# Image and text tokens through deformable sampling, windowed attention and spline layers

A Trainium2 kernel in raw Bass, and a series of changes to it. Each change is traced through the code, then its result is given.

The kernel runs phase by phase, with one instruction stream per engine and hand-placed semaphores between them. In `spline_phase`, layer 1 goes over 16 pairs of 328 token columns, each in eight blocks `j` through a ring of four `f` buffers, and layer 2 goes over 41 groups of 128 tokens. The scalar engine makes positions, folds and squares, the vector engine forms the spline values and selects them by interval, and the tensor engine multiplies the high and low parts with the split weights. `share` lays layer 2 buffers over layer 1 buffers: the spare group over `w_low`, `w2` over `w_high`, and `f_high` and `f_rest` over `f`. `f_used`, raised once per block by the last matmul that reads it, tells the other engines when those bytes are free.

## The inputs

The reference program's inputs, by name, type and shape:

~~~text
x: float32 [32, 3, 96, 96]
x_txt: int32 [32, 128]
L0_tok_stem_w: float32 [96, 3, 4, 4]
L0_tok_stem_b: float32 [96]
L0_tok_bn1_g: float32 [96]
L0_tok_bn1_b: float32 [96]
L0_tok_bn1_m: float32 [96]
L0_tok_bn1_v: float32 [96]
L0_tok_off_w: float32 [32, 96, 4, 4]
L0_tok_off_b: float32 [32]
L0_tok_dcn_w: float32 [192, 96, 4, 4]
L0_tok_dcn_b: float32 [192]
L0_tok_bn2_g: float32 [192]
L0_tok_bn2_b: float32 [192]
L0_tok_bn2_m: float32 [192]
L0_tok_bn2_v: float32 [192]
L0_txt_weight: float32 [50257, 192]
L0_attn_Wq: float32 [192, 192]
L0_attn_bq: float32 [192]
L0_attn_Wk: float32 [192, 192]
L0_attn_bk: float32 [192]
L0_attn_Wv: float32 [192, 192]
L0_attn_bv: float32 [192]
L0_attn_Wo: float32 [192, 192]
L0_attn_bo: float32 [192]
L0_ffn_w1: float32 [512, 192, 16]
L0_ffn_w2: float32 [192, 512, 16]
~~~

## The kernel

This version passes the check below. Parts that the changes do not touch are left out, as marked.

~~~python
from contextlib import ExitStack
import concourse.bass as bass
from concourse import mybir
ALU = mybir.AluOpType
ACT = mybir.ActivationFunctionType
F32 = mybir.dt.float32
F32R = mybir.dt.float32r
BF16 = mybir.dt.bfloat16
I32 = mybir.dt.int32
AX_X = mybir.AxisListType.X
P = 128
B = 32
D = 192
D0, D1 = 128, 64
C1 = 96
K = 4
TAPS = K * K
HS = 24
PIX = HS * HS
HO = 6
VIS = HO * HO
TXT = 128
TOK = VIS + TXT
ROWS = TOK // 2
PAIRS = B // 2
PT = 2 * TOK
ALL = B * TOK
SAMPLES = TAPS * VIS
PATCH = 3 * TAPS
ROWC = 5
PIXC = ROWC * HS
NPIXC = -(-HS // ROWC)
PADPIX = NPIXC * PIXC
LASTPIX = PIX - (NPIXC - 1) * PIXC
HEADS, DH = 12, 16
HG = HEADS // 4
KPAD = 96
HID = 512
NCP = 16
EPS = 1e-5
SLOPE = 0.01
QMAX = 127.0
MAGIC = 12582912.0
NEG = -1.0e30
SPL_SCALE = 13.0 / 32.0
SPL_BIAS = (4.0 * 13.0 / 8.0 + 3.0) / 4.0 - 0.5
VT = B * VIS // P
OT = ALL // P
class Step:
    def __init__(self, engine, sem, base=0):
        self.engine, self.sem, self.base, self.n = engine, sem, base, 0
    def mark(self, ins):
        ins.then_inc(self.sem, 1)
        self.n += 1
        return self.n
    def after(self, n):
        self.engine.wait_ge(self.sem, self.base + n)
    def run(self, ins):
        self.after(self.mark(ins))
def memories(nc, stack):
    def sb(name, shape, dt=F32):
        return stack.enter_context(nc.sbuf_tensor(name, shape, dt))
    def ps(name, shape):
        return stack.enter_context(nc.psum_tensor(name, shape, F32))
    def sem(name):
        return stack.enter_context(nc.semaphore(name))
    return sb, ps, sem
def share(nc, stack, *groups):
    found = []
    for g, group in enumerate(groups):
        with ExitStack() as own:
            keep = stack if g == len(groups) - 1 else own
            found.append([keep.enter_context(nc.sbuf_tensor(name, shape, dt)) for name, shape, dt in group])
    return found
# ... lines 75 to 87 left out
def stem_phase(nc, patches, stem_w, cvec, hT_all, pix_scr, txt_idx, table, txt_scr):
    with ExitStack() as stack:
# ... lines 90 to 129 left out
            def results_out(t, u):
                sp.wait_ge(stem_read, 2 * (4 * t + u) + 2)
                sp.dma_start(pix_scr[bass.ds(4 * t + u, 1), :, :].rearrange("b p n -> p (b n)"),
                             by_pixel[u][0:PIXC, :]).then_inc(pixel_out[u], 16)
                sp.wait_ge(q_done, 4 * t + u + 1)
                sp.dma_start(txt_scr[bass.ds((4 * t + u) * TXT, TXT), :], quant[u][:, :]).then_inc(txt_out[u], 16)
# ... lines 136 to 171 left out
        def _(dve):
            s = Step(dve, bn)
            dve.wait_ge(vectors_in, 32)
            shift = fold_norm(nc, dve, s, bn_pow, rows, std, inv, half)
            nc.vector.tensor_tensor(w[0:PATCH, :], w[0:PATCH, :], inv[0:PATCH, :], ALU.mult).then_inc(w_ready, 1)
            nc.vector.tensor_copy(w[KPAD:KPAD + 1, :], shift[KPAD:KPAD + 1, :]).then_inc(w_ready, 1)
            def image(t, u, first):
# ... lines 179 to 196 left out
                s.run(nc.vector.tensor_tensor(q[:, :], q[:, :], e[:, :], ALU.subtract))
                nc.vector.tensor_tensor(q[:, :], e[:, :], q[:, :], ALU.add).then_inc(q_done, 1)
            for u in range(4):
                image(0, u, True)
# ... lines 201 to 226 left out
        def _(act):
            def image(t, u, first):
# ... lines 229 to 231 left out
                y = hT_all[0:C1, bass.ds((4 * t + u) * PIX, PIX)].rearrange("p (h n) -> p h n", h=2)
                nc.scalar.activation(y, chan[0:C1, u % 2, :, 0:PIX // 2], ACT.Copy, scale=SLOPE).then_inc(scaled, 1)
                nc.scalar.activation(by_pixel[u][0:PIXC, :], pix[0:PIXC, u % 2, 0:NPIXC * C1], ACT.Copy,
                                     scale=SLOPE).then_inc(scaled, 1)
# ... lines 236 to 240 left out
def offset_phase(nc, off_w, off_vec, grid, hT_all, pos_scr):
    GI = 8
    NG = B // GI
    C2 = 2 * TAPS
    with ExitStack() as stack:
# ... lines 246 to 277 left out
        def _(dve):
            dve.wait_ge(weights_in, 48)
            dve.wait_ge(conv_done, 1)
            nc.vector.scalar_tensor_tensor(pos[:, :], acc[:, 0:GI * VIS], bias[:, 0:1], base[:, :],
                                           ALU.add, ALU.add).then_inc(pos_ready, 1)
def sample_phase(nc, pos_scr, pix_neg, pix_scr, samp_all):
    S2 = SAMPLES // 2
    with ExitStack() as stack:
# ... lines 286 to 305 left out
            def load(b, u):
                sp.dma_start(pos[u][0:PIXC, :], pos_scr[bass.ds(b, 1), :].rearrange("a n -> (a n)")
                             .partition_broadcast(PIXC)).then_inc(pos_in[u], 16)
# ... lines 309 to 316 left out
            def load(b, u):
                pool.dma_start(h[u][0:PIXC, :], pix_scr[bass.ds(b, 1), :, :].rearrange("b p n -> p (b n)")
                               ).then_inc(h_in[u], 16)
# ... lines 320 to 326 left out
        def _(dve):
            def weigh(t, u, first):
# ... lines 329 to 334 left out
                nc.vector.tensor_tensor(wt[0:PIXC, u], dy[u][0:PIXC],
                                        hx[u][0:PIXC, :].rearrange("p (a n) -> p a n", a=1)
                                        .to_broadcast([PIXC, NPIXC, SAMPLES]), ALU.mult).then_inc(weights, 1)
            for u in range(2):
                weigh(0, u, True)
# ... lines 340 to 343 left out
        def _(act):
# ... lines 345 to 355 left out
            def store(t, u):
                act.wait_ge(product, 2 * t + u + 1)
                nc.scalar.activation(
                    samp_all[0:C1, :, bass.ds((2 * t + u) * VIS, VIS)],
                    acc[0:C1, u, :, 0:S2].rearrange("p h (k n) -> p h k n", n=VIS), ACT.Copy).then_inc(stored, 1)
            distances(0, 0, True)
            distances(0, 1, True)
# ... lines 363 to 407 left out
        def _(sp):
            sp.dma_start(rows[:, :, :], vec).then_inc(vectors_in, 16)
            sp.dma_start(w[0:C1, :, :], dcn_w).then_inc(vectors_in, 16)
            for t in range(VT):
                sp.wait_ge(tok_ready, t + 1)
                sp.dma_start(vis_scr[t * P:(t + 1) * P, :], tok[:, t, :]).then_inc(tok_out, 16)
            sp.wait_ge(tok_out, 16 * VT)
        @block.gpsimd
        def _(pool):
            pool.memset(half[:, :], -0.5).then_inc(half_set, 1)
            pool.wait_ge(half_set, 1)
            pool.wait_ge(bn, 1)
            pool.tensor_tensor(inv[:, :], std[:, :], half[:, :], ALU.pow).then_inc(bn_pow, 1)
# ... lines 421 to 465 left out
LN_VAR = 9
LN_STEPS = 16
def attend_phase(nc, a, vis_scr, txt_scr, h_scr, w_raw, w1_in):
    SCALE = DH ** -0.5
    SC = HG * TOK
    NX = 18
    with ExitStack() as stack:
# ... lines 473 to 493 left out
        qh = sb("attend_q_high", [P, HG, PT], F32R)
        q1, k1, k2 = ([sb(f"attend_{k}{u}", [P, HG, PT], F32R) for u in range(2)] for k in ("q1_", "k1_", "k2_"))
        va = [sb(f"attend_v{u}", [P, 4, HEADS, 32]) for u in range(2)]
        mx = sb("attend_max", [P, 2, 4, 32])
# ... lines 498 to 524 left out
        CONSTS = 16 * len(loads)
        X, Q, K_, V = (0, 1), (3, 4, 5), (8, 9, 10), (13, 16)
        Y, SUM, MAX, MIX = (2, 12), (6, 14), (7, 15), (11, 17)
        START = dict(X=(0, 1), Q=(2, 3, 4), K=(5, 6, 7), V=(8, 9), MAX=10)
        SPLIT0, SPLITS = 2 * HG + 1, 2 * HG + 2
        SKIPPED = X + Q + K_ + V + (MAX[1],)
        def use(t, k):
            n = len(START["X"] + START["Q"] + START["K"] + START["V"]) // 2 + NX // 2 * t + k // 2
            if isinstance(t, int):
                n += t == 0 and k == 0
                past = SKIPPED + X[:1] if t == PAIRS else [j for j in SKIPPED if j < k] if t == PAIRS - 1 else []
                n -= sum(j % 2 == k % 2 for j in past)
            return k % 2, n
        def start(k):
            return k % 2, k // 2
        @block.sync
        def _(sp):
# ... lines 542 to 546 left out
            def load(t, u):
                b = bass.ds(2 * t, 2)
                even, odd = x[u][:, 0:4:2, :], x[u][:, 1:4:2, :]
                sp.dma_start(even[0:VIS], vis[:, b, :]).then_inc(x_in[u], 16)
                sp.dma_start(even[VIS:ROWS], txt[0:rest, b, :]).then_inc(x_in[u], 16)
                sp.dma_start(odd[0:ROWS], txt[rest:TXT, b, :]).then_inc(x_in[u], 16)
            def leave(t, u):
                sp.wait_ge(h_ready, 2 * t + 2)
                sp.dma_start(h_scr[bass.ds(t * PT, PT), :].rearrange("(n p) d -> p n d", p=ROWS),
                             h2[u][0:ROWS]).then_inc(h_out[u], 16)
            load(0, 0)
# ... lines 558 to 570 left out
        def _(pool):
# ... lines 572 to 582 left out
            def pair(tt, u):
# ... lines 584 to 588 left out
                pool.tensor_tensor(resid[u][0:ROWS], x[u][0:ROWS],
                                   bo[0:ROWS, :, :].to_broadcast([ROWS, 4, D]), ALU.add).then_inc(resid_ready, 1)
            pair(0, 0)
            pair(0, 1)
# ... lines 593 to 596 left out
        def _(dve):
# ... lines 598 to 602 left out
            def norm_in(tt, u):
                dve.wait_ge(x_in[u], 48 * tt + 48)
                layer_stats(nc, dve, Step(dve, ln, LN_STEPS * (2 * tt + u)), dve_held, x[u], stats, mv, ve)
            def norm_out(tt, u, turned):
                t = 2 * tt + u
                if turned is not None:
                    bank, c = turned
                    dve.wait_ge(filled[bank], c + 1)
                layer_rest(nc, dve, Step(dve, ln, LN_STEPS * t), pow_done, t + 1, x[u], xn, mv, ve, rstd,
                           tmp).then_inc(xn_ready, 1)
            def maximum(a, q):
                n, h = divmod(q, 2)
                dve.wait_ge(by_query, 4 * a + q + 1)
                nc.vector.tensor_reduce(mx[0:ROWS, n, 2 * h:2 * h + 2, 0:HG],
                                        sc[0:ROWS, :, 0:SC].rearrange("p j (g n) -> p j g n", n=TOK),
                                        AX_X, ALU.max).then_inc(maxed, 1)
            def double(a):
                dve.wait_ge(maxed, 4 * a + 4)
                nc.vector.tensor_copy(mx[0:ROWS, :, :, HG:2 * HG], mx[0:ROWS, :, :, 0:HG]).then_inc(doubled, 1)
            def low(at, count, dst, high, factor):
                bank, c = at
                cols = dst.shape[-1]
                dve.wait_ge(split, count)
                nc.vector.scalar_tensor_tensor(dst, high.bitcast(F32), factor, xb[:, bank, 0:cols], ALU.mult,
                                               ALU.add).then_inc(emptied[bank], 1)
            def low_q(u, g, at, count):
                low(at, count, q1[u][:, g, :], qh[:, g, :], minus_low[:, 0:1])
            def low_k(u, g, at, count):
                low(at, count, k2[u][:, g, :], k1[u][:, g, :], -1.0)
            def low_max(at, count):
                low(at, count, mT[:], mh[:], minus_low[:, 1:2])
            def values(u, i, at):
                bank, c = at
                dve.wait_ge(filled[bank], c + 1)
                nc.vector.tensor_copy(va[u][0:ROWS, 2 * i:2 * i + 2, :, 0:DH],
                                      xb[0:ROWS, bank, 0:2 * D].rearrange("p (n h d) -> p n h d", n=2, d=DH)
                                      ).then_inc(emptied[bank], 1)
            def invert(g, at):
                bank, c = at
                dve.wait_ge(emptied[bank], c + 1)
                cols = slice(g * TOK, (g + 1) * TOK)
                nc.vector.reciprocal(rec[:, cols], total[:, cols]).then_inc(inverted, 1)
            def weigh(a, at):
                bank, c = at
                dve.wait_ge(filled[bank], c + 1)
                dve.wait_ge(inverted, HG * a + HG)
                nc.vector.tensor_tensor(oT[:], xb[:, bank, 0:SC].rearrange("p (g n) -> p g n", n=TOK),
                                        rec[:].rearrange("p (g n) -> p g n", n=TOK), ALU.mult).then_inc(emptied[bank], 1)
            def residual(u, i, at):
                bank, c = at
                dve.wait_ge(filled[bank], c + 1)
                nc.vector.tensor_tensor(h2[u][0:ROWS, 2 * i:2 * i + 2, :],
                                        xb[0:ROWS, bank, 0:2 * D].rearrange("p (n d) -> p n d", n=2),
                                        resid[u][0:ROWS, 2 * i:2 * i + 2, :], ALU.add).then_inc(emptied[bank], 1)
                dve.wait_ge(emptied[bank], c + 1)
                dve.sem_inc(h_ready, 1)
# ... lines 659 to 721 left out
        def _(act):
            act.wait_ge(const_in, CONSTS)
            def turned(i, at):
                bank, c = at
                rows = (D0, D1)[i]
                act.wait_ge(filled[bank], c + 1)
                nc.scalar.activation(xT[0:rows, i, :], xb[0:rows, bank, 0:PT], ACT.Copy).then_inc(emptied[bank], 1)
            def high(dst, at):
                bank, c = at
                act.wait_ge(filled[bank], c + 1)
                nc.scalar.activation(dst, xb[:, bank, 0:dst.shape[-1]], ACT.Copy).then_inc(split, 1)
            def sums(at):
                bank, c = at
                act.wait_ge(filled[bank], c + 1)
                nc.scalar.activation(total[:], xb[:, bank, 0:SC], ACT.Copy).then_inc(emptied[bank], 1)
            def expo(a, q):
                c, h = divmod(q, 2)
                act.wait_ge(by_key, 4 * a + q + 1)
                nc.scalar.activation(prT[0:ROWS, c, 6 * h:6 * h + 6, :].rearrange("p (j g) n -> p j (g n)", j=2),
                                     tp[0:ROWS, 2 * h:2 * h + 2, 0:SC], ACT.Exp, scale=SCALE).then_inc(exped, 1)
            def pair(tt, u, more=True):
                t = 2 * tt + u
                v = 1 - u
                for i in range(2):
                    for q in range(4):
                        expo(2 * t + i, q)
                        if i == 0 and more:
# ... lines 749 to 751 left out
                            if q == 2:
                                for g in range(2):
                                    high(qh[:, g, :], use(t, Q[g]))
                    if i == 0 and more:
                        high(qh[:, 2, :], use(t, Q[2]))
                    sums(use(t, SUM[i]))
                    if i == 0 or more:
                        high(mh[:], use(t, MAX[i]))
                    if i == 0 and more:
                        for g in range(HG):
                            high(k1[v][:, g, :], use(t, K_[g]))
            for i in range(2):
                turned(i, start(START["X"][i]))
            for g in range(HG):
                high(qh[:, g, :], start(START["Q"][g]))
            for g in range(HG):
                high(k1[0][:, g, :], start(START["K"][g]))
            high(mh[:], start(START["MAX"]))
            for u in range(2):
                pair(0, u)
# ... lines 772 to 777 left out
        def _(pe):
# ... lines 779 to 781 left out
            def claim(at):
                bank, c = at
                if not (isinstance(c, int) and c == 0):
                    pe.wait_ge(emptied[bank], c)
                return bank
            def read(*at):
                for bank, c in at:
                    pe.wait_ge(emptied[bank], c + 1)
# ... lines 790 to 799 left out
            def project(w, g, at):
                bank = claim(at)
                nc.tensor.matmul(xb[:, bank, 0:PT], w[0:D0, 0, g, :], xT[0:D0, 0, :], start=True, stop=False)
                nc.tensor.matmul(xb[:, bank, 0:PT], w[0:D1 + 1, 1, g, :], xT[0:D1 + 1, 1, :],
                                 start=False, stop=True).then_inc(filled[bank], 1)
            def values(i, at):
# ... lines 806 to 936 left out
def spline_phase(nc, a, h_scr, hid_scr, out, w_raw, w1_in):
    S1 = 6
    W2X = 2 * D0
    MC = HID // P
    HALVES = 8
    RING = 4
    HALF = S1 // 2
    HC = HALF * PT
    C1_ = S1 * PT
    CH = HID // P
    C2_ = 4 * HID
    SPLIT = HID
    L1F, L1U = 2 * HALVES, HALVES
    with ExitStack() as stack:
        sb, ps, sem = memories(nc, stack)
        layer1_low = [("spline1_weights_low", [P, HALVES, HALF * HID], F32R)]
        layer2_spare = ([(f"spline2_f_low{i}", [P, SPLIT], F32R) for i in range(RING)] +
                        [(f"spline2_v_{k}{u}", [P, SPLIT], F32R) for k in ("high", "low") for u in range(2)] +
                        [("spline2_s", [P, C2_], F32)] +
                        [(f"spline2_weights_{k}", [P, 4, CH, D], F32R) for k in ("high", "low")])
        (w_low,), spare = share(nc, stack, layer1_low, layer2_spare)
        f_low, v_high, v_low, s_ = spare[0:4], spare[4:6], spare[6:8], spare[8]
        w2_high, w2_low = spare[9:11]
        (w2,), (w_high,) = share(nc, stack, [("spline2_weights", [P, 4, 4 * CH, D], F32)],
                                 [("spline1_weights_high", [P, HALVES, HALF * HID], F32R)])
        f, f2 = share(nc, stack, [(f"spline1_f{i}", [P, C2_], F32R) for i in range(RING)],
                      [(f"spline2_f_high{i}", [P, SPLIT], F32R) if n == 0 else
                       (f"spline2_f{i}", [P, C2_ - SPLIT], F32) for i in range(RING) for n in range(2)])
        f_high, f_rest = f2[0::2], f2[1::2]
        n_, t_, a_, b_ = ([sb(f"spline_{k}{u}", [P, C2_]) for u in range(2)] for k in ("n", "t", "a", "b"))
        bias1 = sb("spline1_offset", [P, S1])
        bias2 = sb("spline2_offset", [P, 4])
        fold = sb("spline_fold", [P, 3])
        ident = sb("spline1_identity", [P, P])
        minus_half = sb("spline1_half", [P, 4])
        x = sb("spline1_x", [P, 4, D])
        xn = sb("spline1_xn", [P, 4, W2X])
        stats, mv = sb("spline1_stats", [P, 4, 6]), sb("spline1_mv", [P, 4, 2])
        ve, rstd, tmp = (sb(f"spline1_{k}", [P, 4]) for k in ("ve", "rstd", "tmp"))
        hid = [sb(f"spline1_hid{m}", [P, PT]) for m in range(MC)]
        acc = ps("spline1_acc", [P, MC, 512])
        xT = ps("spline1_xT", [P, 2, 512])
        acc2 = ps("spline2_acc", [P, 2, 512])
        S_FREE, W2_FREE, W2_LOW_FREE = (HALVES * (PAIRS - 1) + j for j in (4, 6, 8))
        x2 = [xn[:].rearrange("p n d -> p (n d)")[:, u * HID:(u + 1) * HID].rearrange("p (c n) -> p c n", c=CH)
              for u in range(2)]
        h = [x[:, u, :] for u in range(2)]
        y = [x[:, 2 + u, :] for u in range(2)]
        dve_held, pool_held = sem("spline1_dve_held"), sem("spline1_pool_held")
        const_in, half_set, fold_set = sem("spline_const_in"), sem("spline1_half_set"), sem("spline_fold_set")
        w_high_ready, w_low_ready = sem("spline1_w_high"), sem("spline1_w_low")
        w2_in = [sem(f"spline2_w_in{i}") for i in range(4)]
        w2_high_ready, w2_ready = sem("spline2_w_high"), sem("spline2_w_ready")
        x_in = sem("spline1_x_in")
        ln, pow_done, xn_ready, twice = (sem(f"spline1_{k}") for k in ("ln", "pow", "xn_ready", "twice"))
        xT_ready = sem("spline1_xT_ready")
        s_ready, n_ready, fold_ready, t_ready = (sem(f"spline_{k}") for k in ("s_ready", "n_ready", "fold_ready", "t_ready"))
        a2_ready, b_ready, b2_ready = (sem(f"spline_{k}") for k in ("a2_ready", "b_ready", "b2_ready"))
        outer_ready, inner_ready, v_ready = (sem(f"spline_{k}") for k in ("outer", "inner", "v_ready"))
        high_ready, low_ready = sem("spline_high_ready"), sem("spline_low_ready")
        f_ready, f_used = sem("spline_f_ready"), sem("spline_f_used")
        summed, emptied = sem("spline1_summed"), sem("spline1_emptied")
        hid_out = [sem(f"spline1_hid_out{m}") for m in range(MC)]
        x2_in = [sem(f"spline2_x_in{u}") for u in range(2)]
        h_in = [sem(f"spline2_h_in{u}") for u in range(2)]
        y_ready = sem("spline2_y_ready")
        y_out = [sem(f"spline2_y_out{u}") for u in range(2)]
        block = stack.enter_context(nc.Block())
        @block.sync
        def _(sp):
            sp.dma_start(ident[:], a["identity"]).then_inc(const_in, 16)
            sp.dma_start(bias1[:], a["spline1_bias"]).then_inc(const_in, 16)
            sp.dma_start(bias2[:], a["spline2_bias"]).then_inc(const_in, 16)
            def load(t):
                sp.dma_start(x[0:ROWS], h_scr[bass.ds(t * PT, PT), :].rearrange("(n p) d -> p n d", p=ROWS)
                             ).then_inc(x_in, 16)
            def reload(t):
                sp.wait_ge(xn_ready, t)
                load(t)
            def leave(t):
                for m in range(MC):
                    sp.wait_ge(emptied, MC * t + m + 1)
                    sp.dma_start(hid_scr[:, m, bass.ds(t * PT, PT)], hid[m][:]).then_inc(hid_out[m], 16)
            def load_x(q, u):
                sp.dma_start(x2[u], hid_scr[:, :, bass.ds(q * P, P)]).then_inc(x2_in[u], 16)
            def load_h(q, u):
                sp.dma_start(h[u], h_scr[bass.ds(q * P, P), :]).then_inc(h_in[u], 16)
# ... lines 1024 to 1040 left out
            for i in range(4):
                sp.wait_ge(f_used, HALVES * (PAIRS - 1) + 2 * i + 2)
                sp.dma_start(w2[:, i], a["w2"][:, i]).then_inc(w2_in[i], 16)
            def move_x(q, u):
                sp.wait_ge(s_ready, S1 * PAIRS + 4 * q + 4)
                load_x(q + 2, u)
            def move_h(q, u, more=True):
                sp.wait_ge(y_ready, q + 1)
                sp.dma_start(out[bass.ds(q * P, P), :], y[u]).then_inc(y_out[u], 16)
                if more:
                    load_h(q + 2, u)
# ... lines 1052 to 1076 left out
            def power(t):
                pool.wait_ge(ln, LN_STEPS * t + LN_VAR)
                pool.tensor_tensor(rstd[0:ROWS, :], ve[0:ROWS, :], minus_half[0:ROWS, :], ALU.pow).then_inc(pow_done, 1)
            def double(t):
                pool.wait_ge(xn_ready, t + 1)
                pool.sem_inc(pool_held, 1)
                pool.tensor_copy(xn[0:ROWS, :, D:W2X], xn[0:ROWS, :, D0:D]).then_inc(twice, 1)
# ... lines 1084 to 1089 left out
        def _(dve):
            def norm_in(t):
                dve.wait_ge(x_in, 16 * t + 16)
                layer_stats(nc, dve, Step(dve, ln, LN_STEPS * t), dve_held, x, stats, mv, ve)
            def norm_out(t, first=False):
                if not first:
                    dve.wait_ge(xT_ready, t)
                layer_rest(nc, dve, Step(dve, ln, LN_STEPS * t), pow_done, t + 1, x, xn, mv, ve, rstd,
                           tmp).then_inc(xn_ready, 1)
            def weight_low(j):
                dve.wait_ge(w_high_ready, j + 1)
                nc.vector.tensor_tensor(w_low[:, j, :], w_raw[:, j, :], w_high[:, j, :].bitcast(F32),
                                        ALU.subtract).then_inc(w_low_ready, 1)
            def outer(g, u, cols):
                dve.wait_ge(a2_ready, g + 1)
                nc.vector.scalar_tensor_tensor(a_[u][:, 0:cols], t_[u][:, 0:cols], 2.0, a_[u][:, 0:cols],
                                               ALU.subtract, ALU.mult).then_inc(outer_ready, 1)
            def inner(g, u, cols):
                dve.wait_ge(b2_ready, g + 1)
                nc.vector.scalar_tensor_tensor(b_[u][:, 0:cols], t_[u][:, 0:cols], 1.0, b_[u][:, 0:cols],
                                               ALU.subtract, ALU.mult).then_inc(inner_ready, 1)
            def value(g, u, cols):
                dve.wait_ge(outer_ready, g + 1)
                dve.wait_ge(inner_ready, g + 1)
                nc.vector.tensor_tensor(b_[u][:, 0:cols], b_[u][:, 0:cols], a_[u][:, 0:cols],
                                        ALU.subtract).then_inc(v_ready, 1)
            def low1(k, u):
                dve.wait_ge(high_ready, k + 1)
                nc.vector.tensor_tensor(t_[u][:, 0:C1_].bitcast(F32R), b_[u][:, 0:C1_], a_[u][:, 0:C1_],
                                        ALU.subtract).then_inc(low_ready, 1)
            def low2(q, u):
                dve.wait_ge(high_ready, PAIRS + q + 1)
                nc.vector.tensor_tensor(v_low[u][:], b_[u][:, 0:SPLIT], v_high[u][:].bitcast(F32),
                                        ALU.subtract).then_inc(low_ready, 1)
            def take1(k, u, j, first):
                i, half = divmod(j, 2)
                cols = slice(half * HC, (half + 1) * HC)
                if j == 0:
                    dve.wait_ge(low_ready, k + 1)
                if not (first and j < RING):
                    dve.wait_ge(f_used, HALVES * k + j - RING + 1)
                for part, v in enumerate((a_[u], t_[u])):
                    nc.vector.scalar_tensor_tensor(f[j % RING][:, part * HC:(part + 1) * HC], n_[u][:, cols], MAGIC + i,
                                                   v[:, cols], ALU.is_equal, ALU.mult).then_inc(f_ready, 1)
            def take2(q, u, i):
                if i == 0:
                    dve.wait_ge(low_ready, PAIRS + q + 1)
                dve.wait_ge(f_used, L1U * PAIRS + 4 * q + i - RING + 1)
                for dst, n, v in ((f_high[i], n_[u][:, 0:SPLIT], v_high[u][:].bitcast(F32)),
                                  (f_low[i], n_[u][:, 0:SPLIT], v_low[u][:].bitcast(F32)),
                                  (f_rest[i], n_[u][:, SPLIT:C2_], b_[u][:, SPLIT:C2_])):
                    nc.vector.scalar_tensor_tensor(dst[:], n, MAGIC + i, v, ALU.is_equal, ALU.mult).then_inc(f_ready, 1)
            def tile1(tt, u, first=False, more=True, more2=True):
                k, v = 2 * tt + u, 1 - u
                for j in range(HALVES):
                    take1(k, u, j, first)
                    if first and j < 4:
# ... lines 1147 to 1150 left out
                        if more2:
                            norm_out(k + 2)
                        outer(k + 1, v, C1_ if more else C2_)
                    if j == 6:
                        inner(k + 1, v, C1_ if more else C2_)
                        value(k + 1, v, C1_ if more else C2_)
                if more:
                    low1(k + 1, v)
                else:
                    low2(0, 0)
            def weight2_low(i):
                dve.wait_ge(w2_high_ready, i + 1)
                nc.vector.tensor_tensor(w2_low[:, i], w2[:, i, 0:CH, :], w2_high[:, i].bitcast(F32),
                                        ALU.subtract).then_inc(w2_ready, 1)
            def tile2(tt, u, first=False, more=True, early=False):
                q, v = 2 * tt + u, 1 - u
                take2(q, u, 0)
                if more:
                    outer(PAIRS + q + 1, v, C2_)
                take2(q, u, 1)
                if more:
                    inner(PAIRS + q + 1, v, C2_)
                take2(q, u, 2)
                if more:
                    value(PAIRS + q + 1, v, C2_)
                if first:
                    dve.wait_ge(f_used, W2_LOW_FREE)
                    weight2_low(0)
                take2(q, u, 3)
                if first:
                    for i in range(1, 4):
                        weight2_low(i)
                if more:
                    low2(q + 1, v)
                if not first:
                    leave(tt - 1 if u == 0 else tt, q - 1, v, early)
            def leave(tt, q, u, early):
                dve.wait_ge(f_used, L1U * PAIRS + 4 * q + 4)
                dve.wait_ge(h_in[u], 16 * tt + 16)
                if not early:
                    dve.wait_ge(y_out[u], 16 * tt)
                nc.vector.scalar_tensor_tensor(y[u], acc2[:, u, 0:D], 1.0 / 6.0, h[u], ALU.mult,
                                               ALU.add).then_inc(y_ready, 1)
            norm_in(0)
            norm_out(0, True)
            weight_low(0)
            norm_in(1)
            norm_out(1)
            for j in range(1, 4):
                weight_low(j)
            outer(0, 0, C1_)
            inner(0, 0, C1_)
            value(0, 0, C1_)
            low1(0, 0)
# ... lines 1205 to 1221 left out
        def _(act):
            act.wait_ge(const_in, 48)
            act.wait_ge(fold_set, 3)
            def weight_high(j):
                act.wait_ge(w1_in, 16)
                nc.scalar.activation(w_high[:, j, :], w_raw[:, j, :], ACT.Copy).then_inc(w_high_ready, 1)
            def folds(g, src, t, cols):
                nc.scalar.activation(t[:, 0:cols], src[:, 0:cols], ACT.Abs, bias=fold[:, 0:1],
                                     scale=4.0).then_inc(fold_ready, 1)
                act.wait_ge(fold_ready, 2 * g + 1)
                nc.scalar.activation(t[:, 0:cols], t[:, 0:cols], ACT.Abs, bias=fold[:, 1:2]).then_inc(fold_ready, 1)
                act.wait_ge(fold_ready, 2 * g + 2)
                nc.scalar.activation(t[:, 0:cols], t[:, 0:cols], ACT.Abs, bias=fold[:, 2:3]).then_inc(t_ready, 1)
            def square_outer(g, u, cols):
                act.wait_ge(t_ready, g + 1)
                nc.scalar.activation(a_[u][:, 0:cols], t_[u][:, 0:cols], ACT.Square, bias=2.0,
                                     scale=-1.0).then_inc(a2_ready, 1)
            def square_inner(g, u, cols):
                nc.scalar.activation(b_[u][:, 0:cols], t_[u][:, 0:cols], ACT.Relu, bias=1.0,
                                     scale=-1.0).then_inc(b_ready, 1)
                act.wait_ge(b_ready, g + 1)
                nc.scalar.activation(b_[u][:, 0:cols], b_[u][:, 0:cols], ACT.Square, scale=2.0).then_inc(b2_ready, 1)
            def round_in(u, src, cols):
                nc.scalar.activation(n_[u][:, 0:cols], src[:, 0:cols], ACT.Copy, bias=MAGIC).then_inc(n_ready, 1)
            def basis1(k, u, first=False):
                act.wait_ge(xT_ready, k + 1)
                if not first:
                    act.wait_ge(f_ready, L1F * (k - 1))
                for r in range(S1):
                    nc.scalar.activation(t_[u][:, r * PT:(r + 1) * PT], xT[:, r // 4, 0:PT], ACT.Identity,
                                         bias=bias1[:, r:r + 1], scale=SPL_SCALE).then_inc(s_ready, 1)
                act.wait_ge(s_ready, S1 * (k + 1))
# ... lines 1254 to 1257 left out
            def high1(k, u):
                act.wait_ge(v_ready, k + 1)
                nc.scalar.activation(a_[u][:, 0:C1_].bitcast(F32R), b_[u][:, 0:C1_], ACT.Copy).then_inc(high_ready, 1)
            def position(tt, q, u, dst):
                act.wait_ge(x2_in[u], 16 * tt + 16)
                for r in range(4):
                    nc.scalar.activation(dst[:, r * HID:(r + 1) * HID].rearrange("p (c n) -> p c n", c=CH), x2[u],
                                         ACT.Identity, bias=bias2[:, r:r + 1], scale=SPL_SCALE).then_inc(s_ready, 1)
                act.wait_ge(s_ready, S1 * PAIRS + 4 * q + 4)
            def before2(tt, q, u):
                act.wait_ge(n_ready, PAIRS + q)
                position(tt, q, u, s_)
                act.wait_ge(v_ready, PAIRS + q - 1)
                folds(PAIRS + q, s_, t_[u], C2_)
                square_outer(PAIRS + q, u, C2_)
            def after2(q, u):
                act.wait_ge(f_ready, L1F * PAIRS + 12 * (q - 1))
                round_in(u, s_, C2_)
                square_inner(PAIRS + q, u, C2_)
            def high2(q, u):
                act.wait_ge(v_ready, PAIRS + q + 1)
                nc.scalar.activation(v_high[u][:], b_[u][:, 0:SPLIT], ACT.Copy).then_inc(high_ready, 1)
            def weight2_high(i):
                act.wait_ge(w2_in[i], 16)
                nc.scalar.activation(w2_high[:, i], w2[:, i, 0:CH, :], ACT.Copy).then_inc(w2_high_ready, 1)
            def empty(t, first=False):
                for m in range(MC):
                    if m < MC - 1:
                        act.wait_ge(summed, (MC - 1) * t + m + 1)
                    else:
                        act.wait_ge(f_used, HALVES * t + HALVES)
                    if not first:
                        act.wait_ge(hid_out[m], 16 * t)
                    nc.scalar.activation(hid[m][:], acc[:, m, 0:PT], ACT.Copy, scale=1.0 / 6.0).then_inc(emptied, 1)
            for j in range(4):
                weight_high(j)
            basis1(0, 0, True)
# ... lines 1295 to 1301 left out
            def tile1(tt, u, first=False):
                k = 2 * tt + u
                empty(k - 2, first)
                basis1(k, u)
                high1(k, u)
            tile1(1, 0, True)
            tile1(1, 1)
            with act.Fori(2, PAIRS // 2) as tt:
                for u in range(2):
                    tile1(tt, u)
            empty(PAIRS - 2)
            act.wait_ge(f_ready, L1F * (PAIRS - 1))
            position(0, 0, 0, t_[0])
            round_in(0, t_[0], C2_)
            folds(PAIRS, t_[0], t_[0], C2_)
            square_outer(PAIRS, 0, C2_)
            square_inner(PAIRS, 0, C2_)
            act.wait_ge(f_used, S_FREE)
            high2(0, 0)
            act.wait_ge(f_ready, L1F * PAIRS)
            before2(0, 1, 1)
            act.wait_ge(f_used, W2_FREE)
            weight2_high(0)
            weight2_high(1)
            after2(1, 1)
            weight2_high(2)
            before2(1, 2, 0)
            empty(PAIRS - 1)
            weight2_high(3)
            high2(1, 1)
            def tile2(tt, u):
                q = 2 * tt + u
                after2(q, u)
                before2(tt + 1 if u else tt, q + 1, 1 - u)
                high2(q, u)
            tile2(1, 0)
            with act.Fori(1, OT // 2 - 1) as tt:
# ... lines 1339 to 1341 left out
            after2(OT - 1, 0)
            high2(OT - 1, 0)
        @block.tensor
        def _(pe):
# ... lines 1346 to 1354 left out
                last.then_inc(xT_ready, 1)
            def layer1(k, first=False, more=True):
                for j in range(HALVES):
                    if first:
                        pe.wait_ge(w_low_ready, j + 1)
                    pe.wait_ge(f_ready, L1F * k + 2 * j + 2)
                    for m in range(MC):
                        if j == 0 and not first:
                            pe.wait_ge(emptied, MC * (k - 1) + m + 1)
                        for r in range(HALF):
                            start, stop = j == 0 and r == 0, j == HALVES - 1 and r == HALF - 1
                            at = r * HID + m * P
                            high, low = w_high[:, j, at:at + P], w_low[:, j, at:at + P]
                            x_high, x_low = (f[j % RING][:, part * HC + r * PT:part * HC + (r + 1) * PT]
                                              for part in range(2))
                            z = acc[:, m, 0:PT]
                            nc.tensor.matmul(z, high, x_high, start=start, stop=False)
                            nc.tensor.matmul(z, high, x_low, start=False, stop=False)
                            last = nc.tensor.matmul(z, low, x_high, start=False, stop=stop)
                        if j == HALVES - 1 and m < MC - 1:
                            last.then_inc(summed, 1)
                    last.then_inc(f_used, 1)
                    if j == 4 and more:
                        turn(k + 2)
            def layer2(q, u, first=False):
                z = acc2[:, u, 0:D]
                for i in range(4):
                    if first and u == 0:
                        pe.wait_ge(w2_in[i], 16)
                        pe.wait_ge(w2_ready, i + 1)
                    pe.wait_ge(f_ready, L1F * PAIRS + 12 * q + 3 * i + 3)
                    if i == 0 and not first:
                        pe.wait_ge(y_ready, q - 1)
                    for r in range(4 * CH):
                        cols = slice(r * P, (r + 1) * P)
                        start, stop = i == 0 and r == 0, i == 3 and r == 4 * CH - 1
                        if r < CH:
                            nc.tensor.matmul(z, f_high[i][:, cols], w2_high[:, i, r, :], start=start, stop=False)
                            nc.tensor.matmul(z, f_high[i][:, cols], w2_low[:, i, r, :], start=False, stop=False)
                            last = nc.tensor.matmul(z, f_low[i][:, cols], w2_high[:, i, r, :], start=False, stop=False)
                        else:
                            cols = slice((r - CH) * P, (r - CH + 1) * P)
                            last = nc.tensor.matmul(z, f_rest[i][:, cols], w2[:, i, r, :],
                                                    start=False, stop=stop)
                    last.then_inc(f_used, 1)
            pe.wait_ge(const_in, 48)
            turn(0, True)
            turn(1)
            layer1(0, True)
            with pe.Fori(1, PAIRS - 2) as k:
                layer1(k)
            layer1(PAIRS - 2, more=False)
# ... lines 1407 to 1413 left out
def program(nc, a, out):
    def scratch(name, *shape):
        return nc.dram_tensor(name, shape, F32, kind="Internal").ap()
# ... lines 1417 to 1423 left out
    with ExitStack() as stack:
        sb, ps, sem = memories(nc, stack)
        w1_in = sem("spline1_w_in")
        with nc.sbuf_tensor("spline1_weights_raw", [P, 8, 3 * HID], F32) as w_raw:
# ... lines 1428 to 1439 left out
def layouts(i):
    import numpy as np
    f32 = np.float32
    def rep(*v):
        v = np.stack([np.asarray(x) for x in v])
        return np.broadcast_to(v[None], (P,) + v.shape)
# ... lines 1446 to 1452 left out
    def chunks(w):
        r = np.zeros((P, 2) + w.shape[1:], w.dtype)
        r[:, 0], r[0:D1, 1] = w[0:D0], w[D0:D]
        return r
    def heads(w):
        w = w.reshape(w.shape[:-1] + (HG, 4, DH))
        return np.concatenate([w, w], -1).reshape(w.shape[:-3] + (HG, P))
    def biased(w, b):
        r = chunks(w)
        r[D1, 1] = b
        return r
# ... lines 1464 to 1473 left out
    r1 = np.tile(np.array([0, 1, 2, 3, 0, 1], f32), (P, 1))
    r1[D1:P, 4:6] += 2
    return {
        "w1": w1t,
        "w2": w2t,
        "spline1_bias": (SPL_BIAS - r1 / 4).astype(f32),
        "spline2_bias": np.tile((SPL_BIAS - np.arange(4) / 4).astype(f32), (P, 1)),
# ... lines 1481 to 1485 left out
        "pick": np.tile(-((row % 32 == group) | (row % 32 == HG + group)).astype(f32)[..., None], (1, 1, ROWS)),
        "minus_low": -np.concatenate([row % 32 >= DH, (row % 32 >= HG) & (row % 32 < 2 * HG)], 1).astype(f32),
        "identity": np.eye(P, dtype=f32),
        "mask": np.tile(np.where(dist <= 64, 0.0, NEG).astype(f32), (1, 1, 3)),
# ... lines 1490 to 1495 left out
        "off_bias": np.tile(np.asarray(i["L0_tok_off_b"])[:, None], (4, 1)),
        "off_grid": np.tile(grid.reshape(2 * TAPS, VIS), (4, 8)),
# ... lines 1498 to 1501 left out
def kernel(**inputs):
# ... lines 1503 to 1507 left out
    aps = {k: nc.dram_tensor(k, v.shape, mybir.dt.from_np(v.dtype), kind="ExternalInput").ap()
           for k, v in arrays.items()}
    out = nc.dram_tensor("out", (B, TOK, D), F32, kind="ExternalOutput").ap()
# ... lines 1511 to 1513 left out
~~~

## The check

Each version is built for the chip and then run in the instruction-level simulator with its race detector on. The run must end, and the outputs must be finite and agree with the reference within bounds. A version can fail by a data race (a PSUM bank conflict among them), a semaphore race, a deadlock, NaN or inf, wrong values, a read of memory that it has not written, or a refusal by the build. The simulator fills memory that was never written with NaN and refuses most reads of bytes that still belong to an earlier tile.

## Change 1, to the kernel above

~~~diff
--- before.py
+++ after.py
@@ -1316,12 +1316,12 @@
             folds(PAIRS, t_[0], t_[0], C2_)
             square_outer(PAIRS, 0, C2_)
             square_inner(PAIRS, 0, C2_)
+            act.wait_ge(f_used, W2_FREE)
+            high2(0, 0)
+            weight2_high(0)
             act.wait_ge(f_used, S_FREE)
-            high2(0, 0)
             act.wait_ge(f_ready, L1F * PAIRS)
             before2(0, 1, 1)
-            act.wait_ge(f_used, W2_FREE)
-            weight2_high(0)
             weight2_high(1)
             after2(1, 1)
             weight2_high(2)
@@ -1364,13 +1364,13 @@
                         for r in range(HALF):
                             start, stop = j == 0 and r == 0, j == HALVES - 1 and r == HALF - 1
                             at = r * HID + m * P
-                            high, low = w_high[:, j, at:at + P], w_low[:, j, at:at + P]
-                            x_high, x_low = (f[j % RING][:, part * HC + r * PT:part * HC + (r + 1) * PT]
+                            high, low = w_high[:, j, at:at + P], w_low[:, j, at:at + P].bitcast(F32R)
+                            f_high, f_low_ = (f[j % RING][:, part * HC + r * PT:part * HC + (r + 1) * PT]
                                               for part in range(2))
                             z = acc[:, m, 0:PT]
-                            nc.tensor.matmul(z, high, x_high, start=start, stop=False)
-                            nc.tensor.matmul(z, high, x_low, start=False, stop=False)
-                            last = nc.tensor.matmul(z, low, x_high, start=False, stop=stop)
+                            nc.tensor.matmul(z, high, f_high, start=start, stop=False)
+                            nc.tensor.matmul(z, high, f_low_, start=False, stop=False)
+                            last = nc.tensor.matmul(z, low, f_high, start=False, stop=stop)
                         if j == HALVES - 1 and m < MC - 1:
                             last.then_inc(summed, 1)
                     last.then_inc(f_used, 1)
~~~

On the scalar engine the change moves the `W2_FREE` wait, `high2(0, 0)` and `weight2_high(0)` ahead of the `S_FREE` wait and `before2(0, 1, 1)`, and in `layer1` it renames the moving operands and bitcasts `w_low`. Two things are to be checked: whether `f_used`, `v_ready` and `w2_in[0]` can reach the awaited counts without later scalar work, and whether `layer2` still reads the spline2 `f_high` buffers.

`W2_FREE` is 120 + 6 = 126, which the tensor engine reaches with block `j = 5` of `layer1(15)`. That block waits for `f_ready` 240 + 12 = 252, from `take1(15, 1, 5)`, and its first block waits for `emptied` 60, given by `empty(PAIRS - 2)` above. `high2(0, 0)` waits for `v_ready` 17 from `value(16, 0, C2_)`, which needs `a2_ready` 17 and `b2_ready` 17; `square_outer(PAIRS, 0, C2_)` and `square_inner(PAIRS, 0, C2_)` stand in front of the moved lines. The load of `w2[:, 0]` waits for `f_used` 122, and `move_x`, which waits on `s_ready`, is defined after that loop. No count depends on `before2(0, 1, 1)`. Count 126 also frees `w_low` blocks 0 to 5, which hold `v_high`, `s_` and `w2_high`.

`layer1` assigns `f_high` in its own body, so the name is local there. `layer2` assigns no `f_high` and reads `f_high, f_rest = f2[0::2], f2[1::2]`. `w_low` is declared F32R, so the bitcast keeps bytes and type, and the three products keep their operands.

Verdict: it passes the check.

Result: the version passed the check.

## Change 2, to the kernel above

~~~diff
--- before.py
+++ after.py
@@ -953,10 +953,10 @@
         layer2_spare = ([(f"spline2_f_low{i}", [P, SPLIT], F32R) for i in range(RING)] +
                         [(f"spline2_v_{k}{u}", [P, SPLIT], F32R) for k in ("high", "low") for u in range(2)] +
                         [("spline2_s", [P, C2_], F32)] +
-                        [(f"spline2_weights_{k}", [P, 4, CH, D], F32R) for k in ("high", "low")])
+                        [("spline2_weights_split", [P, 4, CH, 2, D], F32R)])
         (w_low,), spare = share(nc, stack, layer1_low, layer2_spare)
         f_low, v_high, v_low, s_ = spare[0:4], spare[4:6], spare[6:8], spare[8]
-        w2_high, w2_low = spare[9:11]
+        w2_split = spare[9]
         (w2,), (w_high,) = share(nc, stack, [("spline2_weights", [P, 4, 4 * CH, D], F32)],
                                  [("spline1_weights_high", [P, HALVES, HALF * HID], F32R)])
         f, f2 = share(nc, stack, [(f"spline1_f{i}", [P, C2_], F32R) for i in range(RING)],
@@ -999,7 +999,7 @@
         hid_out = [sem(f"spline1_hid_out{m}") for m in range(MC)]
         x2_in = [sem(f"spline2_x_in{u}") for u in range(2)]
         h_in = [sem(f"spline2_h_in{u}") for u in range(2)]
-        y_ready = sem("spline2_y_ready")
+        h_added, y_ready = sem("spline2_h_added"), sem("spline2_y_ready")
         y_out = [sem(f"spline2_y_out{u}") for u in range(2)]
         block = stack.enter_context(nc.Block())
         @block.sync
@@ -1160,7 +1160,7 @@
                     low2(0, 0)
             def weight2_low(i):
                 dve.wait_ge(w2_high_ready, i + 1)
-                nc.vector.tensor_tensor(w2_low[:, i], w2[:, i, 0:CH, :], w2_high[:, i].bitcast(F32),
+                nc.vector.tensor_tensor(w2_split[:, i, :, 1, :], w2[:, i, 0:CH, :], w2_split[:, i, :, 0, :].bitcast(F32),
                                         ALU.subtract).then_inc(w2_ready, 1)
             def tile2(tt, u, first=False, more=True, early=False):
                 q, v = 2 * tt + u, 1 - u
@@ -1189,6 +1189,9 @@
                 dve.wait_ge(h_in[u], 16 * tt + 16)
                 if not early:
                     dve.wait_ge(y_out[u], 16 * tt)
+                nc.vector.scalar_tensor_tensor(h[u], acc2[:, u, D:2 * D], 1.0 / 6.0, h[u], ALU.mult,
+                                               ALU.add).then_inc(h_added, 1)
+                dve.wait_ge(h_added, q + 1)
                 nc.vector.scalar_tensor_tensor(y[u], acc2[:, u, 0:D], 1.0 / 6.0, h[u], ALU.mult,
                                                ALU.add).then_inc(y_ready, 1)
             norm_in(0)
@@ -1279,7 +1282,7 @@
                 nc.scalar.activation(v_high[u][:], b_[u][:, 0:SPLIT], ACT.Copy).then_inc(high_ready, 1)
             def weight2_high(i):
                 act.wait_ge(w2_in[i], 16)
-                nc.scalar.activation(w2_high[:, i], w2[:, i, 0:CH, :], ACT.Copy).then_inc(w2_high_ready, 1)
+                nc.scalar.activation(w2_split[:, i, :, 0, :], w2[:, i, 0:CH, :], ACT.Copy).then_inc(w2_high_ready, 1)
             def empty(t, first=False):
                 for m in range(MC):
                     if m < MC - 1:
@@ -1389,9 +1392,10 @@
                         cols = slice(r * P, (r + 1) * P)
                         start, stop = i == 0 and r == 0, i == 3 and r == 4 * CH - 1
                         if r < CH:
-                            nc.tensor.matmul(z, f_high[i][:, cols], w2_high[:, i, r, :], start=start, stop=False)
-                            nc.tensor.matmul(z, f_high[i][:, cols], w2_low[:, i, r, :], start=False, stop=False)
-                            last = nc.tensor.matmul(z, f_low[i][:, cols], w2_high[:, i, r, :], start=False, stop=False)
+                            nc.tensor.matmul(acc2[:, u, 0:2 * D], f_high[i][:, cols],
+                                             w2_split[:, i, r].rearrange("p s o -> p (s o)"), start=start, stop=False)
+                            last = nc.tensor.matmul(z, f_low[i][:, cols], w2_split[:, i, r, 0, :],
+                                                    start=False, stop=False)
                         else:
                             cols = slice((r - CH) * P, (r - CH + 1) * P)
                             last = nc.tensor.matmul(z, f_rest[i][:, cols], w2[:, i, r, :],
~~~

The change interleaves the high and low weights in `w2_split`, makes one matmul of `f_high` over both halves, and has `leave` add the second half of `acc2` through `h`. Two things are to be checked: whether each `weight2_high(i)` write follows the last `layer1` read of the `w_low` bytes beneath it, and whether `acc2[:, u, D:2 * D]` holds the complete low-weight sum when `leave` reads it.

A `w_low` block `j` is 3 · 512 = 1536 floats. In front of `w2_split` the spare group holds 2048 + 2048 + 2048 = 6144 floats, four blocks, and `w2_split[:, i]` is 4 · 2 · 192 = 1536 floats, so it lies on block 4 + i. Block 6 is last read by `j = 6` of `layer1(15)`, which brings `f_used` to 127. Before the write of `weight2_high(2)` the scalar engine has waited for `W2_FREE`, 126; for `w2_in[2]`, whose load waited for 120 + 6 = 126; and, in `after2(1, 1)`, for `f_ready` 256, whose last `take1` waited for `f_used` 124.

None of these covers `j = 6`, so the copy into `w2_split[:, 2]` can overwrite low weights that matmuls still read: a data race. `weight2_high(3)` escapes it, because `empty(PAIRS - 1)` waits for 128 first.

The first matmul of `layer2` has `start` over all 384 columns, and sixteen matmuls of `f_high` fill `D:2 * D`. `leave` waits for `f_used` 128 + 4q + 4, after block `i = 3`, so that sum is complete.

Verdict: it fails with a data race.

Result: the version failed with a data race.

~~~text
RaceCondition: Single-core race (core 0)
WRITE(spline2_weights_split) without proper synchronization with prior op READ(spline1_weights_low) which is PE instruction #12011, but this WRITE is only synchronized with PE instructions through #12008.
Prior Instruction I-8352 :  PE Matmult out=[dt.float32@spline1_acc_set:[[2048, 128], [1, 328]]] in=[dt.float32r@spline1_f2_set:[[2048, 128], [1, 328]], dt.float32r@spline1_weights_low_set+9216:[[12288, 128], [1, 128]]] start_tensor_calc=False stop_tensor_calc=False tile_size=(128, 128) tile_position=(0, 0) 
Current Instruction I-6940 : ACT Activation wait:S[spline2_w_in2]>=16 out=[dt.float32r@spline2_weights_split_set+3072:[[6144, 128], [384, 4], [1, 192]]] in=[dt.float32@spline2_weights_set+6144:[[12288, 128], [1, 768]], 0, 1, 0] func=ActivationFunctionType.Copy  update:S[spline2_w_high]++1
~~~

## Change 3, to the kernel above

~~~diff
--- before.py
+++ after.py
@@ -953,10 +953,10 @@
         layer2_spare = ([(f"spline2_f_low{i}", [P, SPLIT], F32R) for i in range(RING)] +
                         [(f"spline2_v_{k}{u}", [P, SPLIT], F32R) for k in ("high", "low") for u in range(2)] +
                         [("spline2_s", [P, C2_], F32)] +
-                        [(f"spline2_weights_{k}", [P, 4, CH, D], F32R) for k in ("high", "low")])
+                        [("spline2_weights_split", [P, 4, CH, 2, D], F32R)])
         (w_low,), spare = share(nc, stack, layer1_low, layer2_spare)
         f_low, v_high, v_low, s_ = spare[0:4], spare[4:6], spare[6:8], spare[8]
-        w2_high, w2_low = spare[9:11]
+        w2_split = spare[9]
         (w2,), (w_high,) = share(nc, stack, [("spline2_weights", [P, 4, 4 * CH, D], F32)],
                                  [("spline1_weights_high", [P, HALVES, HALF * HID], F32R)])
         f, f2 = share(nc, stack, [(f"spline1_f{i}", [P, C2_], F32R) for i in range(RING)],
@@ -999,7 +999,7 @@
         hid_out = [sem(f"spline1_hid_out{m}") for m in range(MC)]
         x2_in = [sem(f"spline2_x_in{u}") for u in range(2)]
         h_in = [sem(f"spline2_h_in{u}") for u in range(2)]
-        y_ready = sem("spline2_y_ready")
+        h_added, y_ready = sem("spline2_h_added"), sem("spline2_y_ready")
         y_out = [sem(f"spline2_y_out{u}") for u in range(2)]
         block = stack.enter_context(nc.Block())
         @block.sync
@@ -1160,7 +1160,7 @@
                     low2(0, 0)
             def weight2_low(i):
                 dve.wait_ge(w2_high_ready, i + 1)
-                nc.vector.tensor_tensor(w2_low[:, i], w2[:, i, 0:CH, :], w2_high[:, i].bitcast(F32),
+                nc.vector.tensor_tensor(w2_split[:, i, :, 1, :], w2[:, i, 0:CH, :], w2_split[:, i, :, 0, :].bitcast(F32),
                                         ALU.subtract).then_inc(w2_ready, 1)
             def tile2(tt, u, first=False, more=True, early=False):
                 q, v = 2 * tt + u, 1 - u
@@ -1189,6 +1189,9 @@
                 dve.wait_ge(h_in[u], 16 * tt + 16)
                 if not early:
                     dve.wait_ge(y_out[u], 16 * tt)
+                nc.vector.scalar_tensor_tensor(h[u], acc2[:, u, D:2 * D], 1.0 / 6.0, h[u], ALU.mult,
+                                               ALU.add).then_inc(h_added, 1)
+                dve.wait_ge(h_added, q + 1)
                 nc.vector.scalar_tensor_tensor(y[u], acc2[:, u, 0:D], 1.0 / 6.0, h[u], ALU.mult,
                                                ALU.add).then_inc(y_ready, 1)
             norm_in(0)
@@ -1279,7 +1282,8 @@
                 nc.scalar.activation(v_high[u][:], b_[u][:, 0:SPLIT], ACT.Copy).then_inc(high_ready, 1)
             def weight2_high(i):
                 act.wait_ge(w2_in[i], 16)
-                nc.scalar.activation(w2_high[:, i], w2[:, i, 0:CH, :], ACT.Copy).then_inc(w2_high_ready, 1)
+                act.wait_ge(f_used, HALVES * (PAIRS - 1) + 5 + i)
+                nc.scalar.activation(w2_split[:, i, :, 0, :], w2[:, i, 0:CH, :], ACT.Copy).then_inc(w2_high_ready, 1)
             def empty(t, first=False):
                 for m in range(MC):
                     if m < MC - 1:
@@ -1389,9 +1393,10 @@
                         cols = slice(r * P, (r + 1) * P)
                         start, stop = i == 0 and r == 0, i == 3 and r == 4 * CH - 1
                         if r < CH:
-                            nc.tensor.matmul(z, f_high[i][:, cols], w2_high[:, i, r, :], start=start, stop=False)
-                            nc.tensor.matmul(z, f_high[i][:, cols], w2_low[:, i, r, :], start=False, stop=False)
-                            last = nc.tensor.matmul(z, f_low[i][:, cols], w2_high[:, i, r, :], start=False, stop=False)
+                            nc.tensor.matmul(acc2[:, u, 0:2 * D], f_high[i][:, cols],
+                                             w2_split[:, i, r].rearrange("p s o -> p (s o)"), start=start, stop=False)
+                            last = nc.tensor.matmul(z, f_low[i][:, cols], w2_split[:, i, r, 0, :],
+                                                    start=False, stop=False)
                         else:
                             cols = slice((r - CH) * P, (r - CH + 1) * P)
                             last = nc.tensor.matmul(z, f_rest[i][:, cols], w2[:, i, r, :],
~~~

The change interleaves high and low weights in `w2_split`, merges two matmuls into one, adds the second half of `acc2` through `h`, and gives `weight2_high(i)` an `f_used` wait. Two things are to be checked: whether count `5 + i` covers every `w_low` byte under `w2_split[:, i]`, and whether `h_added` orders the write of `h[u]` before its read for `y[u]` at every `q`.

The spare group holds 6144 floats in front of `w2_split`, four `w_low` blocks of 1536. `w2_split[:, i]` is 4 · 2 · 192 = 1536 floats and lies on block 4 + i. The last reads of that block are the matmuls of `j = 4 + i` in `layer1(15)`, and their final one brings `f_used` to 120 + 5 + i. The Trainium skill's page "TensorE: Matmul & The Clock Gate" states that matmuls complete in program order, so this count covers the whole block. The waits 125 to 128 cannot block for ever: `act.wait_ge(f_ready, L1F * PAIRS)` has already seen all 256 selections, and `empty(PAIRS - 2)` has freed `acc`.

Each `leave` issues one `h_added` increment on the write of `h[u]` and then waits for `q + 1`. `tile2` calls it for `q - 1`, in order from 0, so the count is exactly `q + 1` when that write completes. The skill's page "VectorE: DVE Perf Modes" names a semaphore between the two as one cure for a stale same-engine read after write. `load_h` refills `h[u]` only after `y_ready`.

Verdict: it passes the check.

Result: the version passed the check.

## Change 4, on top of change 3

~~~diff
--- before.py
+++ after.py
@@ -977,7 +977,7 @@
         acc = ps("spline1_acc", [P, MC, 512])
         xT = ps("spline1_xT", [P, 2, 512])
         acc2 = ps("spline2_acc", [P, 2, 512])
-        S_FREE, W2_FREE, W2_LOW_FREE = (HALVES * (PAIRS - 1) + j for j in (4, 6, 8))
+        S_FREE, W2_LOW_FREE = HALVES * (PAIRS - 1) + 4, HALVES * PAIRS
         x2 = [xn[:].rearrange("p n d -> p (n d)")[:, u * HID:(u + 1) * HID].rearrange("p (c n) -> p c n", c=CH)
               for u in range(2)]
         h = [x[:, u, :] for u in range(2)]
@@ -1324,7 +1324,6 @@
             high2(0, 0)
             act.wait_ge(f_ready, L1F * PAIRS)
             before2(0, 1, 1)
-            act.wait_ge(f_used, W2_FREE)
             weight2_high(0)
             weight2_high(1)
             after2(1, 1)
~~~

The change removes the name `W2_FREE` and the scalar engine's wait on it, and writes `W2_LOW_FREE` as `HALVES * PAIRS`. Two things are to be checked: whether the `f_used` wait inside `weight2_high(i)` alone keeps each write to `w2_split[:, i]` behind the last `layer1` read of the `w_low` bytes beneath it, and whether `W2_LOW_FREE` keeps the value that `weight2_low(0)` needs.

With the wait gone, the scalar engine reaches `weight2_high(0)` having waited for `f_used` at `S_FREE`, 124. Inside, it waits for `HALVES * (PAIRS - 1) + 5 + i`, which is 125, 126, 127 and 128. `w2_split` starts 6144 floats into the spare group, and each `w2_split[:, i]` is 1536 floats, so it covers exactly `w_low` block 4 + i. Block `j = 4 + i` of `layer1(15)` raises `f_used` to 125 + i with its last matmul, so every write follows the last read beneath it. Only `weight2_high(0)` now starts at a lower count, 125 in place of 126; `weight2_high(1)` still waits for 126 in front of `after2(1, 1)`.

`HALVES * PAIRS` is 8 · 16 = 128, and the old tuple gave 8 · 15 + 8 = 128. `tile2` waits for it before `weight2_low(0)`, and `weight2_low(1)` to `weight2_low(3)` follow on the same queue. All eight blocks of `layer1(15)` are then done, so the low halves in blocks 4 to 7 are free. `S_FREE` stays 124.

Verdict: it passes the check.

Result: the version passed the check.

## Change 5, on top of change 3

~~~diff
--- before.py
+++ after.py
@@ -1324,7 +1324,6 @@
             high2(0, 0)
             act.wait_ge(f_ready, L1F * PAIRS)
             before2(0, 1, 1)
-            act.wait_ge(f_used, W2_FREE)
             weight2_high(0)
             weight2_high(1)
             after2(1, 1)
~~~

The change deletes the scalar engine's wait for `f_used` to reach `W2_FREE` between `before2(0, 1, 1)` and `weight2_high(0)`. Two things are to be checked: whether the wait inside `weight2_high(i)` covers every `w_low` byte that `w2_split[:, i]` overlays, and whether the writes of `after2(1, 1)` to `n_[1]` and `b_[1]` stay ordered behind their earlier readers by the waits that remain.

`w2_split` begins after 2048 + 2048 + 2048 = 6144 floats of the spare group, and `w2_split[:, i]` has 1536 floats, the size of one `w_low` block, so it overlays block 4 + i alone. `layer1(15)` raises `f_used` to 120 + j + 1 when block `j` ends, which is 125 + i for this block. The line `act.wait_ge(f_used, HALVES * (PAIRS - 1) + 5 + i)` asks for that number. `weight2_high(0)` needs 125 and the deleted 126 was one more than it uses; `weight2_high(1)` asks for 126 itself.

`n_[1]` was last read by `take1(15, 1, j)`, and those instructions raise `f_ready` to 16 · 16 = 256. `b_[1]` was last read by `high1(15, 1)` and then `low1(15, 1)`, which waits for `high_ready` 16; `take1(15, 1, 0)` waits for `low_ready` 16. `after2(1, 1)` opens with `act.wait_ge(f_ready, L1F * PAIRS + 12 * (q - 1))`, again 256, so all those reads are complete before `round_in` and `square_inner` write. No matmul reads `n_` or `b_`, so `f_used` plays no part there.

Verdict: it passes the check.

Result: the version passed the check.

## Change 6, to the kernel above

~~~diff
--- before.py
+++ after.py
@@ -999,7 +999,7 @@
         hid_out = [sem(f"spline1_hid_out{m}") for m in range(MC)]
         x2_in = [sem(f"spline2_x_in{u}") for u in range(2)]
         h_in = [sem(f"spline2_h_in{u}") for u in range(2)]
-        y_ready = sem("spline2_y_ready")
+        h_added, y_ready = sem("spline2_h_added"), sem("spline2_y_ready")
         y_out = [sem(f"spline2_y_out{u}") for u in range(2)]
         block = stack.enter_context(nc.Block())
         @block.sync
@@ -1189,6 +1189,9 @@
                 dve.wait_ge(h_in[u], 16 * tt + 16)
                 if not early:
                     dve.wait_ge(y_out[u], 16 * tt)
+                nc.vector.scalar_tensor_tensor(h[u], acc2[:, u, D:2 * D], 1.0 / 6.0, h[u], ALU.mult,
+                                               ALU.add).then_inc(h_added, 1)
+                dve.wait_ge(h_added, q + 1)
                 nc.vector.scalar_tensor_tensor(y[u], acc2[:, u, 0:D], 1.0 / 6.0, h[u], ALU.mult,
                                                ALU.add).then_inc(y_ready, 1)
             norm_in(0)
~~~

The change adds a semaphore `h_added` and, in `leave`, an instruction that adds a scaled `acc2[:, u, D:2 * D]` into `h[u]` before `y[u]` is computed. Two things are to be checked: whether the matmuls of `layer2` write the columns `D:2 * D` of `acc2` that `leave` reads, and whether `h_added` reaches `q + 1` exactly when the update of `h[u]` for that `q` has completed.

In `layer2` the output is `z = acc2[:, u, 0:D]`, and all four `nc.tensor.matmul` calls there write `z`, columns 0 to 191. The new instruction reads `acc2[:, u, D:2 * D]`, columns 192 to 383, and no printed line writes them. `acc`, `xT` and `acc2` take 4 + 2 + 2 = 8 banks, all of PSUM, and these columns lie in banks that an earlier phase had for its own buffers.

The first `leave`, for `q = 0`, passes its `f_used` and `h_in` waits and then reads columns 192 to 383 of `acc2[:, 0]`. `spline_phase` has not written those bytes, and the simulator refuses the read. On a chip `start` would not help: the Trainium skill's page "PSUM — Partial Sum Buffer" states that it clears bits and not data, so stale contents would be added to `h[u]` and `y[u]` would be wrong.

`h_added` is raised once per call and awaited at `q + 1`, so the order of the write and read of `h[u]` is right. The operand in front of it is the fault.

Verdict: it reads memory that it has not written, or goes out of bounds.

Result: the version read memory that it had not written, or went out of bounds.

~~~text
RuntimeError: Attempt to read data for psum tensor spline2_acc (id: 11) accessed memory that's potentially conflicting with
  - attend_spare (line 64, 
~~~
